# A change to a kernel

A Trainium2 kernel in raw Bass. Each change is traced through the code before it is run; then its result is given, and at the end why.

## The inputs

The reference program's inputs, by name, type and shape:

~~~text
x: float32 [8, 112, 112, 256]
L0_conv_w: float32 [8, 3, 3, 32, 32]
L0_conv_bias: float32 [256]
L1_conv_conv_w: float32 [256, 4]
L1_conv_conv_b: float32 [256]
L1_conv_w_i: float32 [8, 32, 32]
L1_conv_w_f: float32 [8, 32, 32]
L1_conv_w_z: float32 [8, 32, 32]
L1_conv_w_o: float32 [8, 32, 32]
L1_conv_R: float32 [8, 4, 32, 32]
L1_conv_b: float32 [8, 4, 32]
L1_conv_gn_w: float32 [256]
L2_conv_Wq: float32 [8, 256]
L2_conv_bq: float32 [8]
L2_conv_Wk: float32 [8, 256]
L2_conv_bk: float32 [8]
L2_conv_Wv: float32 [256, 256]
L2_conv_bv: float32 [256]
L2_conv_Wo: float32 [256, 256]
L2_conv_bo: float32 [256]
L3_conv_wg: float32 [3, 3, 256]
L3_conv_wg1: float32 [3, 3, 256]
L3_conv_g_gamma: float32 [256]
L3_conv_g_beta: float32 [256]
L3_conv_g_mean: float32 [256]
L3_conv_g_var: float32 [256]
L3_conv_g1_gamma: float32 [256]
L3_conv_g1_beta: float32 [256]
L3_conv_g1_mean: float32 [256]
L3_conv_g1_var: float32 [256]
L3_conv_out_gamma: float32 [256]
L3_conv_out_beta: float32 [256]
L3_conv_out_mean: float32 [256]
L3_conv_out_var: float32 [256]
~~~

## The kernel

This version passes the check below. Parts that the changes do not touch are left out, as marked.

~~~python
from contextlib import ExitStack
import numpy as np
import concourse.bass as bass
from concourse import mybir
F32 = mybir.dt.float32
F16 = mybir.dt.float16
BF16 = mybir.dt.bfloat16
ACT = mybir.ActivationFunctionType
ALU = mybir.AluOpType
AX = mybir.AxisListType
P = 128
NH = 8
DH = 32
GROUP = 8
ROWS = 4
SLOTS = 4
EPS_GN = 1e-5
TAPS = 9
KT = 4
GATES = ((0, -1.0), (1, -1.0), (2, -2.0), (3, -1.0))
PRE = 1024.0
HS = 32.0
CAP = 1.0e17
# ... lines 24 to 30 stand in the diff
DT = 0.2
EPS_BN = 1e-3
class Chain:
    def __init__(self, eng, sem, base=0):
        self.eng, self.sem, self.base, self.n = eng, sem, base, 0
    def link(self, ins):
        self.n += 1
        ins.then_inc(self.sem, 1)
        self.eng.wait_ge(self.sem, self.base + self.n)
def wait_apart(eng, k, sem, value):
    eng.wait_ge(sem, value)
    eng.sem_inc(k["passed"], 1)
def dims(x):
    b, h, w, c = x.shape
    return b, h, w, c
def consts(nc, ctx):
    def sb(name, shape, dt=F32):
        return ctx.enter_context(nc.sbuf_tensor(name, shape, dt))
    k = {}
    k["ident"] = sb("ident", [P, P])
    k["mean8"] = sb("mean8", [P, P])
    k["ones"] = sb("ones", [P, P])
    k["zeros"] = sb("zeros", [P, 130])
    made = ctx.enter_context(nc.semaphore("consts_made"))
    k["passed"] = ctx.enter_context(nc.semaphore("waits_passed"))
    with nc.Block() as block:
        @block.gpsimd
        def _(pool):
# ... lines 59 to 71 left out
class Norm:
    LINKS = 11
    def __init__(self, nc, ctx, name, nstat):
        sb = lambda n, s: ctx.enter_context(nc.sbuf_tensor(f"{name}_{n}", s, F32))
# ... lines 76 to 83 left out
        self.ps = ctx.enter_context(nc.psum_tensor(f"{name}_ps", [P, 512], F32))
        s = lambda n: ctx.enter_context(nc.semaphore(f"{name}_{n}"))
        self.chan_ready, self.group_ready, self.var_ready, self.rstd_ready = map(
            s, ("chan_ready", "group_ready", "var_ready", "rstd_ready"))
    def vector(self, v, c, u, scale, shift, mean=None):
# ... lines 89 to 92 left out
        c.link(v.tensor_copy(self.gm[:], self.ps[:, 0:2]))
        c.link(v.tensor_tensor(self.t[:], self.gm[:, 0:1], self.gm[:, 0:1], ALU.mult))
        c.link(v.tensor_tensor(self.var[:], self.gm[:, 1:2], self.t[:], ALU.subtract))
# ... lines 96 to 100 left out
        c.link(v.tensor_tensor(scale, self.r[:], self.t[:], ALU.mult))
        c.link(v.tensor_tensor(self.t[:], self.gm[:, 0:1], scale, ALU.mult))
        c.link(v.tensor_scalar(shift, self.t[:], -1.0, None, ALU.mult))
    def tensor(self, pe, u, mean8):
        pe.wait_ge(self.chan_ready, u + 1)
        pe.matmul(self.ps[:, 0:2], mean8[:], self.mv[:], start=True, stop=True).then_inc(self.group_ready, 1)
    def scalar(self, act, u):
        act.wait_ge(self.var_ready, u + 1)
        act.activation(self.lnv[:], self.var[:], ACT.Ln).then_inc(self.rstd_ready, 1)
        act.wait_ge(self.rstd_ready, 2 * u + 1)
        act.activation(self.r[:], self.lnv[:], ACT.Exp, scale=-0.5).then_inc(self.rstd_ready, 1)
def layer0(nc, k, x, conv_w, conv_bias, w1, b1, y1, xn_d, xc_d):
    B, H, W, C = dims(x)
    T = H * W
    NG = H // ROWS
    N = ROWS * W
    WP = W + 2
    ctx = ExitStack()
    with ctx:
        sb = lambda n, s, d=F32: ctx.enter_context(nc.sbuf_tensor(n, s, d))
        sem = lambda n: ctx.enter_context(nc.semaphore(n))
# ... lines 122 to 125 left out
        bias = sb("l0_bias", [P, 2])
# ... lines 127 to 129 left out
        xn = sb("l0_xn", [P, KT - 1 + T])
# ... lines 131 to 135 left out
        xc = sb("l0_xc", [P, 2, N])
        psT = [ctx.enter_context(nc.psum_tensor(f"l0_psT{i}", [P, 512], F32)) for i in range(2)]
        psC = [ctx.enter_context(nc.psum_tensor(f"l0_psC{i}", [P, 512], F32)) for i in range(2)]
# ... lines 139 to 150 left out
        block = ctx.enter_context(nc.Block())
        @block.sync
        def _(sp):
# ... lines 154 to 158 left out
            sp.dma_start(bias[:], conv_bias.rearrange("(h p) -> p h", p=P), allow_slow_non_contiguous=True).then_inc(w_loaded, 16)
            sp.dma_start(cwt[:], w1.rearrange("(h p) k -> p h k", p=P)).then_inc(w_loaded, 16)
            sp.dma_start(cbt[:], b1.rearrange("(h p) -> p h", p=P), allow_slow_non_contiguous=True).then_inc(w_loaded, 16)
            for free in (y_stored, xn_stored, *xc_out):
                sp.sem_inc(free, 16)
            with sp.Fori(0, B) as b:
                for hf in range(2):
# ... lines 166 to 175 left out
                    sp.dma_start(xn_d[hf, b, :, 0:T], xn[:, KT - 1:KT - 1 + T]).then_inc(xn_stored, 16)
                    with sp.Fori(0, NG // 2) as j:
                        for s in range(2):
                            sp.wait_ge(xc_done, u * NG + j * 2 + (s + 3))
                            sp.dma_start(xc_d[hf, b, :, bass.ds((j * 2 + s) * N, N)], xc[:, s]).then_inc(xc_out[s], 16)
            for d in (xn_d, xc_d):
                for hf in range(2):
                    sp.dma_start(d[hf, :, :, T:T + NSTEP].rearrange("b p t -> p b t"),
                                 k["zeros"][:, 0:B * NSTEP].rearrange("p (b t) -> p b t", t=NSTEP)).then_inc(padded, 16)
            sp.wait_ge(padded, 64)
            sp.wait_ge(y_stored, 16 + 16 * 2 * B)
            sp.wait_ge(xn_stored, 16 + 16 * 2 * B)
            for s in range(2):
                sp.wait_ge(xc_out[s], 16 + 16 * B * NG)
        @block.tensor
        def _(pe):
            pe.sem_inc(turned, SLOTS)
# ... lines 193 to 219 left out
        def _(act):
            act.preload_act_table_set("natural_log_exp_and_others")
            act.sem_inc(copied, 2)
            with act.Fori(0, B) as b:
                for hf in range(2):
# ... lines 225 to 235 left out
                    with act.Fori(0, NG) as g:
                        act.activation(xn[:, bass.ds(g * N + (KT - 1), N)], y[:, bass.ds(g * N, N)], ACT.Identity,
                                       scale=aff[:, 2:3], bias=aff[:, 3:4]).then_inc(xn_done, 1)
                    with act.Fori(0, NG // 2) as j:
                        for s in range(2):
                            q = u * NG + j * 2 + s
                            act.wait_ge(acc_done, 2 * q + 1)
                            act.activation(sg[:, s], acc[:, s], ACT.Exp, scale=-1.0).then_inc(sig_step, 1)
                            act.wait_ge(acc_done, 2 * q + 2)
                            act.activation(sg[:, s], sg[:, s], ACT.Ln, bias=1.0).then_inc(sig_step, 1)
                            act.wait_ge(sig_step, q * 3 + 2)
                            act.activation(sg[:, s], sg[:, s], ACT.Exp, scale=-1.0).then_inc(sig_step, 1)
        K = 2 * Norm.LINKS + 3 + 5 * NG
        @block.vector
        def _(v):
            v.sem_inc(added, 2)
            v.sem_inc(xc_done, 2)
            v.memset(xn[:, 0:KT - 1], 0.0).then_inc(head_zero, 1)
            v.wait_ge(head_zero, 1)
            v.wait_ge(w_loaded, 16 * LOADS)
            with v.Fori(0, B) as b:
                for hf in range(2):
                    u = b * 2 + hf
                    with v.Fori(0, NG // SLOTS) as j:
                        for s in range(SLOTS):
                            wait_apart(v, k, copied, u * NG + j * SLOTS + (s + 3))
                            v.bn_stats(n0.stat[:, bass.ds(j * SLOTS + s, 1), :],
                                       xp[:, bass.ds((j * SLOTS + s) * ROWS + 1, ROWS), 1:1 + W]).then_inc(counted, 1)
# ... lines 264 to 274 left out
                    c.link(v.tensor_tensor(cst[:], bias[:, hf:hf + 1], n0.ps[:, 4:5], ALU.subtract))
                    wait_apart(v, k, y_stored, u * 16 + 16)
                    wait_apart(v, k, xn_stored, u * 16 + 16)
                    with v.Fori(0, NG // 2) as j:
                        for s in range(2):
                            v.wait_ge(conv_done, u * NG + j * 2 + (s + 1))
                            yt = y[:, bass.ds((j * 2 + s) * N, N)]
                            v.scalar_tensor_tensor(yt.rearrange("p (r w) -> p r w", w=W),
                                                   psC[s][:, 0:N].rearrange("p (r w) -> p r w", w=W), cst[:],
                                                   xp[:, bass.ds((j * 2 + s) * ROWS + 1, ROWS), 1:1 + W],
                                                   ALU.add, ALU.add).then_inc(added, 1)
                            wait_apart(v, k, added, u * NG + j * 2 + (s + 3))
                            v.bn_stats(n1.stat[:, bass.ds(j * 2 + s, 1), :], yt).then_inc(dve, 1)
# ... lines 288 to 290 left out
                    v.sem_inc(y_whole, 1)
                    c0 = c.n
                    with v.Fori(0, NG // 2) as j:
                        for s in range(2):
# ... lines 295 to 297 left out
                            at = lambda t: xn[:, bass.ds((j * 2 + s) * N + t, N)]
                            a = acc[:, s]
                            ci.link(v.tensor_scalar(a, at(0), cwt[:, hf, 0:1], cbt[:, hf:hf + 1], ALU.mult, ALU.add))
                            ci.link(v.scalar_tensor_tensor(a, at(1), cwt[:, hf, 1:2], a, ALU.mult, ALU.add))
                            ci.link(v.scalar_tensor_tensor(a, at(2), cwt[:, hf, 2:3], a, ALU.mult, ALU.add))
                            ci.link(v.scalar_tensor_tensor(a, at(3), cwt[:, hf, 3:4], a, ALU.mult, ALU.add))
                            v.sem_inc(acc_done, 1)
                            v.wait_ge(sig_step, q * 3 + 1)
                            v.tensor_scalar(sg[:, s], sg[:, s], CAP, None, ALU.min).then_inc(acc_done, 1)
                            v.wait_ge(sig_step, q * 3 + 3)
                            v.wait_ge(xc_out[s], u * (8 * NG) + j * 16 + 16)
                            v.tensor_tensor(xc[:, s], a, sg[:, s], ALU.mult).then_inc(xc_done, 1)
# ... lines 310 to 312 left out
        def _(pool):
            pool.memset(wbd[:], 0.0).then_inc(w_zero, 1)
def chunk_steps(T):
    return max(t for t in range(BODY, 129, BODY) if T % (2 * t) == 0)
def layer1_weights(nc, k, ctx, w_gates, R, bias):
    sb = lambda n, s, d=F32: ctx.enter_context(nc.sbuf_tensor(n, s, d))
    wt = sb("l1_wt", [P, 8, P])
    r_hi = sb("l1_r_hi", [P, 8, P], F16)
    r_lo = sb("l1_r_lo", [P, 8, P], F16)
    b_rows = sb("l1_b_rows", [3, 4, 2, 4, DH], BF16)
    one_rows = sb("l1_one_rows", [3, NSTEP * 8], BF16)
    own = ExitStack()
    with own:
        sbo = lambda n, s, d=F32: own.enter_context(nc.sbuf_tensor(n, s, d))
        sem = lambda n: own.enter_context(nc.semaphore(n))
# ... lines 328 to 333 left out
        ps = [own.enter_context(nc.psum_tensor(f"l1w_ps{i}", [P, 512], F32)) for i in range(2)]
        zeroed, loaded, turned, taken, dve = map(sem, ("l1w_zeroed", "l1w_loaded", "l1w_turned", "l1w_taken", "l1w_dve"))
        block = own.enter_context(nc.Block())
        n_loads = 2 * 8 * 4 + 1
        @block.gpsimd
        def _(pool):
            pool.memset(nat[:], 0.0).then_inc(zeroed, 1)
        @block.sync
        def _(sp):
            sp.wait_ge(zeroed, 1)
            for kind in range(2):
                for g, (gi, _) in enumerate(GATES):
                    for hf in range(2):
                        for n in range(4):
                            src = w_gates[g][4 * hf + n] if kind == 0 else R[4 * hf + n, gi]
                            sp.dma_start(nat[32 * n:32 * n + 32, kind, 2 * g + hf, 32 * n:32 * n + 32],
                                         src).then_inc(loaded, 16)
            sp.dma_start(b3[:].rearrange("p a b c d -> p (a b c d)"),
                         bias.rearrange("n g i -> (n g i)").partition_broadcast(3)).then_inc(loaded, 16)
        @block.tensor
        def _(pe):
            pe.wait_ge(loaded, 16 * n_loads)
            for q in range(16):
                if q >= 2:
                    pe.wait_ge(taken, q - 1)
                pe.transpose(ps[q % 2][:, 0:P], nat[:, q // 8, q % 8], k["ident"][:]).then_inc(turned, 1)
        @block.vector
        def _(v):
            c = Chain(v, dve)
            for q in range(16):
                v.wait_ge(turned, q + 1)
                f = GATES[q % 8 // 2][1] * PRE
                if q < 8:
                    v.tensor_scalar(wt[:, q], ps[q % 2][:, 0:P], f, None, ALU.mult).then_inc(taken, 1)
                else:
                    v.tensor_scalar(rt[:, q % 8], ps[q % 2][:, 0:P], f / HS, None, ALU.mult).then_inc(taken, 1)
            v.wait_ge(taken, 16)
            c.link(v.tensor_copy(r_hi[:], rt[:]))
            c.link(v.tensor_tensor(r_lo[:], rt[:], r_hi[:], ALU.subtract))
            v.wait_ge(loaded, 16 * n_loads)
            for g, (gi, f) in enumerate(GATES):
                c.link(v.tensor_scalar(bs[:, g], b3[:, :, :, gi], f * PRE, None, ALU.mult))
            c.link(v.tensor_copy(piece[0][:], bs[:]))
            c.link(v.tensor_tensor(rest[:], bs[:], piece[0][:], ALU.subtract))
            c.link(v.tensor_copy(piece[1][:], rest[:]))
            c.link(v.tensor_tensor(rest[:], rest[:], piece[1][:], ALU.subtract))
            c.link(v.tensor_copy(piece[2][:], rest[:]))
            flat = lambda t: t[:].rearrange("p a b c d -> p (a b c d)")
            c.link(v.tensor_scalar(flat(rest), flat(piece[0]), k["ident"][0:3, 0:1], None, ALU.mult))
            c.link(v.scalar_tensor_tensor(flat(rest), flat(piece[1]), k["ident"][0:3, 1:2], flat(rest), ALU.mult, ALU.add))
            c.link(v.scalar_tensor_tensor(flat(b_rows), flat(piece[2]), k["ident"][0:3, 2:3], flat(rest), ALU.mult, ALU.add))
            c.link(v.memset(one_rows[:], 1.0))
    return wt, r_hi, r_lo, b_rows, one_rows
def layer1_scan(nc, k, weights, xn_d, xc_d, h_d, T):
    B = xn_d.shape[1]
    wt, r_hi, r_lo, b_rows, one_rows = weights
    TC = chunk_steps(T)
# ... lines 391 to 396 stand in the diff
        sem = lambda n: ctx.enter_context(nc.semaphore(n))
# ... lines 398 to 422 stand in the diff
                    sp.dma_start(dst[par][:, hf], src[hf, :, :, bass.ds(c * TC, TC + NSTEP)]
                                 .rearrange("b p t -> p b t")).then_inc(x_in[par], 16)
        def store(sp, c, par):
            for hf in range(2):
                sp.dma_start(h_d[hf, :, :, bass.ds(c * TC, TC)].rearrange("b p t -> p b t"),
                             hs[par][:, hf * B:hf * B + B]).then_inc(h_out[par], 16)
        @block.sync
        def _(sp):
            for par in range(2):
                load(sp, par, par)
                sp.sem_inc(h_out[par], 32)
            if NPAIR > 1:
                with sp.Fori(0, NPAIR - 1) as i:
                    for par in range(2):
                        sp.wait_ge(h_chunk, i * 2 + (par + 1))
                        store(sp, i * 2 + par, par)
                        sp.wait_ge(x_read, i * 2 + (par + 1))
                        load(sp, i * 2 + (par + 2), par)
            for par in range(2):
                sp.wait_ge(h_chunk, 2 * NPAIR - 1 + par)
                store(sp, 2 * NPAIR - 2 + par, par)
            for par in range(2):
# ... lines 445 to 488 stand in the diff
            act.preload_act_table_set("natural_log_exp_and_others")
# ... lines 490 to 519 stand in the diff
                for par in range(2):
                    wait_apart(v, k, h_out[par], i * 32 + 32)
                    with v.Fori(0, NB) as j:
# ... lines 523 to 573 stand in the diff
    sb = lambda n, s, d=F32: ctx.enter_context(nc.sbuf_tensor(n, s, d))
    c2 = dict(
        wqk=sb("l2_wqk", [P, 2, 2 * NH]), wv=sb("l2_wv", [P, 2, 2 * P]), wo=sb("l2_wo", [P, 2, 2 * P]),
        bq=sb("l2_bq", [NH, 1]), bk=sb("l2_bk", [1, NH]), bv=sb("l2_bv", [P, 2]), bo=sb("l2_bo", [1, 2 * P]),
        gw=sb("l1_gw", [P, 2]), head=sb("l2_head", [P, 2, ROWS, NH]), mean32=sb("l1_mean32", [P, P]),
        cen=sb("l1_cen", [P, P]), eps=sb("l1_eps", [P, 1]))
    own = ExitStack()
    with own:
        sbo = lambda n, s, d=F32: own.enter_context(nc.sbuf_tensor(n, s, d))
        sem = lambda n: own.enter_context(nc.semaphore(n))
        qk_nat = sbo("l2_qk_nat", [2 * NH, 2 * P])
        v_nat = sbo("l2_v_nat", [P, 2, 2 * P])
        o_nat = sbo("l2_o_nat", [P, 2, 2 * P])
        ps = [own.enter_context(nc.psum_tensor(f"l2w_ps{i}", [P, 512], F32)) for i in range(2)]
        loaded, small, turned, taken, made, dve = map(
            sem, ("l2w_loaded", "l2w_small", "l2w_turned", "l2w_taken", "l2w_made", "l2w_dve"))
        jobs = [(qk_nat[:, h * P:h * P + P], 2 * NH, c2["wqk"][:, h]) for h in range(2)]
        for nat, dst in ((v_nat, c2["wv"]), (o_nat, c2["wo"])):
            jobs += [(nat[:, fo, ci * P:ci * P + P], P, dst[:, ci, fo * P:fo * P + P])
                     for ci in range(2) for fo in range(2)]
        block = own.enter_context(nc.Block())
        @block.sync
        def _(sp):
            sp.dma_start(qk_nat[0:NH], a["L2_conv_Wq"]).then_inc(loaded, 16)
# ... lines 598 to 600 left out
            sp.dma_start(c2["bq"][:], a["L2_conv_bq"].rearrange("(h o) -> h o", o=1)).then_inc(small, 16)
            sp.dma_start(c2["bk"][:], a["L2_conv_bk"].rearrange("(o h) -> o h", o=1)).then_inc(small, 16)
            sp.dma_start(c2["bo"][:], a["L2_conv_bo"].rearrange("(o h) -> o h", o=1)).then_inc(small, 16)
            sp.dma_start(c2["bv"][:], a["L2_conv_bv"].rearrange("(t p) -> p t", p=P),
                         allow_slow_non_contiguous=True).then_inc(small, 16)
            sp.dma_start(c2["gw"][:], a["L1_conv_gn_w"].rearrange("(t p) -> p t", p=P),
                         allow_slow_non_contiguous=True).then_inc(small, 16)
            sp.wait_ge(small, 80)
        @block.gpsimd
        def _(pool):
# ... lines 611 to 620 left out
        def _(pe):
            pe.wait_ge(loaded, 64)
            for q, (src, rows, _) in enumerate(jobs):
                if q >= 2:
                    pe.wait_ge(taken, q - 1)
                pe.transpose(ps[q % 2][:, 0:rows], src, k["ident"][0:rows, 0:rows]).then_inc(turned, 1)
        @block.vector
        def _(v):
            for q, (_, rows, dst) in enumerate(jobs):
                v.wait_ge(turned, q + 1)
                v.tensor_copy(dst, ps[q % 2][:, 0:rows]).then_inc(taken, 1)
            v.wait_ge(made, 15)
            c = Chain(v, dve)
            c.link(v.tensor_tensor(c2["cen"][:], k["ident"][:], c2["mean32"][:], ALU.subtract))
            c.link(v.tensor_scalar(c2["cen"][:], c2["cen"][:], 1.0 / HS, None, ALU.mult))
    return c2
def layer12(nc, k, c2, y1, h_d, y3_d, ab_d, H, W):
    B = y1.shape[1]
    T = H * W
    NG = H // ROWS
    N = ROWS * W
    C = 2 * P
    R8 = ROWS * NH
    ctx = ExitStack()
    with ctx:
        sb = lambda n, s, d=F32: ctx.enter_context(nc.sbuf_tensor(n, s, d))
        sem = lambda n: ctx.enter_context(nc.semaphore(n))
# ... lines 648 to 653 left out
        bank = [ctx.enter_context(nc.psum_tensor(f"c_bank{i}", [P, 512], F32)) for i in range(7)]
# ... lines 655 to 657 left out
        xn = sb("c_xn", [P, 2, N])
        xr = sb("c_xr", [P, 2, N])
        eq = sb("c_eq", [NH, N])
        rq = sb("c_rq", [NH, N])
# ... lines 662 to 680 left out
        centred, squared, averaged, rs_done, x2_done = map(
            sem, ("c_centred", "c_squared", "c_averaged", "c_rs_done", "c_x2_done"))
        dve, aff_done = sem("c_dve"), sem("c_aff_done")
        names = ("xn", "q", "k", "turned", "eq", "ek", "xt", "qp", "kp", "s", "sn", "ktvp", "ktv", "t", "tt",
# ... lines 685 to 687 left out
        y3_out, ab_ready, gl_ready, ab_out, acc_done = map(sem, ("c_y3_out", "c_ab_ready", "c_gl_ready", "c_ab_out", "c_acc_done"))
        block = ctx.enter_context(nc.Block())
        @block.sync
        def _(sp):
            sp.sem_inc(y3_out, 16)
            sp.sem_inc(ab_out, 16)
            with sp.Fori(0, B) as b:
                with sp.Fori(0, NG // 2) as j:
                    for s in range(2):
                        sp.wait_ge(x2_done, b * (2 * NG) + j * 4 + (2 * s + 2))
                        for dst, src in ((hin, h_d), (yin, y1)):
                            sp.dma_start(dst[s][:], src[:, b, :, bass.ds((j * 2 + s) * N, N)]
# ... lines 700 to 705 left out
                sp.dma_start(ab_d[bass.ds(b, 1)], ab[0:1]).then_inc(ab_out, 16)
            sp.wait_ge(y3_out, 16 + 16 * B * NG)
            sp.wait_ge(ab_out, 16 + 16 * B)
        @block.tensor
        def _(pe):
            with pe.Fori(0, B) as b:
# ... lines 712 to 725 left out
                with pe.Fori(0, NG) as g:
                    i = b * NG + g
                    pe.wait_ge(r["xn"], i * 2 + 2)
# ... lines 729 to 781 left out
        def _(act):
            act.preload_act_table_set("natural_log_exp_and_others")
            act.sem_inc(rs_done, 2)
            with act.Fori(0, B) as b:
                with act.Fori(0, NG // 2) as j:
                    for s in range(2):
                        e = b * (2 * NG) + j * 4 + 2 * s
                        act.wait_ge(x2_done, e + 2)
                        for hf in range(2):
                            act.wait_ge(centred, e + hf + 1)
                            act.activation(rs[s][:, hf], bank[hf][:, 0:N], ACT.Square).then_inc(squared, 1)
                            act.activation(dev[s][:, hf], bank[hf][:, 0:N], ACT.Copy)
                        for hf in range(2):
                            act.wait_ge(averaged, e + hf + 1)
                            act.activation(rs[s][:, hf], bank[2 + hf][:, 0:N], ACT.Ln, bias=c2["eps"][:]).then_inc(lnr, 1)
                            act.wait_ge(lnr, e + hf + 1)
                            act.activation(rs[s][:, hf], rs[s][:, hf], ACT.Exp, scale=-0.5).then_inc(rs_done, 1)
# ... lines 799 to 801 left out
                with act.Fori(0, NG) as g:
                    i = b * NG + g
                    for hf in range(2):
                        act.activation(xn[:, hf], x2[:, hf, bass.ds(g * N, N)], ACT.Identity,
                                       scale=aff[:, hf, 0:1], bias=aff[:, hf, 1:2]).then_inc(r["xn"], 1)
                        act.activation(xr[:, hf], x2[:, hf, bass.ds(g * N, N)], ACT.Copy)
                    act.wait_ge(r["q"], i + 1)
                    act.activation(eq[:], bank[0][0:NH, 0:N], ACT.Exp, bias=c2["bq"][:]).then_inc(r["eq"], 1)
                    act.wait_ge(r["k"], i + 1)
                    act.activation(ek[0:W], bank[1][0:W, 0:R8], ACT.Exp).then_inc(r["ek"], 1)
# ... lines 812 to 817 left out
                    for w in range(ROWS):
                        act.activation(tt[:, w], bank[5 + w // 2][0:NH, (w % 2) * C:(w % 2) * C + C], ACT.Copy,
                                       scale=mq[:, w:w + 1]).then_inc(r["tt"], 1)
# ... lines 821 to 827 left out
                act.activation(gl[:], gv[:], ACT.Ln).then_inc(gl_ready, 1)
                act.wait_ge(gl_ready, b * 2 + 1)
                act.activation(gr[:], gl[:], ACT.Exp, scale=-0.5).then_inc(gl_ready, 1)
# ... lines 831 to 833 left out
        def _(v):
            v.sem_inc(x2_done, 4)
            with v.Fori(0, B) as b:
                with v.Fori(0, NG // 2) as j:
                    for s in range(2):
                        for hf in range(2):
# ... lines 840 to 847 left out
                            v.bn_stats(stat[hf][:, bass.ds(j * 2 + s, 1), :], xo).then_inc(x2_done, 1)
# ... lines 849 to 854 left out
                v.sem_inc(aff_done, 1)
                c.link(v.memset(acc[:], 0.0))
                wait_apart(v, k, dve, c.base + c.n)
                with v.Fori(0, NG) as g:
# ... lines 859 to 865 left out
                    v.tensor_scalar(mq[:], qs[:], float(W), None, ALU.mult).then_inc(r["qp"], 1)
# ... lines 867 to 872 left out
                    v.tensor_tensor(sn[:, 1], bank[4][:, R8:2 * R8], rk[:], ALU.mult).then_inc(r["sn"], 1)
# ... lines 874 to 905 left out
                v.sem_inc(ab_ready, 1)
# ... lines 907 to 909 left out
PWC = 8
def layer3_table(nc, k, a, tab_d):
    C = 2 * P
    CW = C + 2 * HALO
    ctx = ExitStack()
    with ctx:
        sb = lambda n, s, d=F32: ctx.enter_context(nc.sbuf_tensor(n, s, d))
        sem = lambda n: ctx.enter_context(nc.semaphore(n))
        names = ("g", "g1", "out")
        par = {n: sb(f"t3_{n}", [TAPS, 4, C]) for n in names}
# ... lines 920 to 929 left out
        def _(sp):
            for n in names:
                for q, what in enumerate(("gamma", "beta", "mean", "var")):
                    sp.dma_start(par[n][:, q], a[f"L3_conv_{n}_{what}"].partition_broadcast(TAPS)).then_inc(loaded, 16)
# ... lines 934 to 936 left out
            for row, src in ((0, w["g"][:]), (TAPS, w["g1"][:]), (2 * TAPS, sh["g"][0:1]), (2 * TAPS + 1, sh["g1"][0:1]),
                             (2 * TAPS + 2, w["out"][0:1]), (2 * TAPS + 3, sh["out"][0:1])):
                sp.dma_start(tab_d[row:row + src.shape[0]], src).then_inc(stored, 16)
            sp.wait_ge(stored, 6 * 16)
        @block.scalar
        def _(act):
            act.preload_act_table_set("natural_log_exp_and_others")
            for q, n in enumerate(names):
                act.wait_ge(var_ready, q + 1)
                act.activation(l[n][:], par[n][:, 3], ACT.Ln).then_inc(ln_ready, 1)
                act.wait_ge(ln_ready, q + 1)
                act.activation(r[n][:], l[n][:], ACT.Exp, scale=-0.5).then_inc(rs_ready, 1)
        @block.vector
        def _(v):
# ... lines 951 to 953 left out
            for q, n in enumerate(names):
                v.tensor_scalar(par[n][:, 3], par[n][:, 3], EPS_BN, None, ALU.add).then_inc(var_ready, 1)
# ... lines 956 to 967 left out
            v.sem_inc(dve, 1000 - c.n)
def layer3(nc, k, tab_d, y3_d, ab_d, out):
    B, H, W, CW = y3_d.shape
    C = CW - 2 * HALO
# ... lines 972 to 974 left out
    ctx = ExitStack()
    with ctx:
        sb = lambda n, s, d=F32: ctx.enter_context(nc.sbuf_tensor(n, s, d))
        sem = lambda n: ctx.enter_context(nc.semaphore(n))
# ... lines 979 to 985 left out
        so = sb("d_so", [H, W, CE])
# ... lines 987 to 995 left out
        bank = [ctx.enter_context(nc.psum_tensor(f"d_bank{i}", [P, 512], F32)) for i in range(8)]
# ... lines 997 to 1015 left out
        def _(sp):
            for s in range(2):
                sp.sem_inc(res_out[s], 16)
            with sp.Fori(0, B) as b:
                with sp.Fori(0, NU) as n:
                    u = b * NU + n
                    sp.wait_ge(h_free, u + 1)
                    sp.dma_start(xh[:, 1:1 + W, :], y3_d[b, :, :, bass.ds(n * CB, CE)]).then_inc(x_in, 16)
                    sp.dma_start(tab[:, 0:N_TAB, :], tab_d[:, bass.ds(n * CB, CE)].partition_broadcast(H)).then_inc(x_in, 16)
                    sp.dma_start(tab[:, N_TAB:N_TAB + 2, :],
                                 ab_d[b, :, bass.ds(n * CB, CE)].partition_broadcast(H)).then_inc(x_in, 16)
# ... lines 1027 to 1034 left out
            for s in range(2):
                sp.wait_ge(res_out[s], 16 + 16 * (B * NU * NP_IT // 2))
        @block.tensor
        def _(pe):
# ... lines 1039 to 1078 left out
        def _(act):
            act.preload_act_table_set("natural_log_exp_and_others")
            act.sem_inc(sob_taken, 2)
# ... lines 1082 to 1084 left out
            with act.Fori(0, B * NU) as u:
                wait_apart(act, k, reflected, u + 1)
                with act.Fori(0, NPC // 2) as j:
                    for s in range(2):
                        q = u * NPC + j * 2 + s
                        act.wait_ge(sob_done, q + 1)
                        at = bass.ds((j * 2 + s) * PWC, PWC)
                        act.activation(bx[:, at, :], o(4 * s), ACT.Square, scale=0.5)
                        act.activation(by[:, at, :], o(4 * s + 1), ACT.Square, scale=0.5).then_inc(sob_taken, 1)
                with act.Fori(0, NPC // 2) as j:
                    for s in range(2):
# ... lines 1096 to 1098 left out
                        at = bass.ds((j * 2 + s) * PWC + 1, PWC)
# ... lines 1100 to 1113 left out
        def _(pool):
# ... lines 1115 to 1127 left out
            with pool.Fori(0, B * NU) as u:
# ... lines 1129 to 1144 left out
                for it in range(1, 6):
                    src = xh if it % 2 else gh
                    ch = slice(it, CE - it)
                    n = CE - 2 * it
                    with pool.Fori(0, NP_IT // 2) as j:
                        for s in range(2):
# ... lines 1151 to 1157 left out
                            own = q * 3
# ... lines 1159 to 1164 left out
        def _(v):
# ... lines 1166 to 1182 left out
            with v.Fori(0, B * NU) as u:
# ... lines 1184 to 1227 left out
                for it in range(1, 6):
                    src, dst = (xh, gh) if it % 2 else (gh, xh)
# ... lines 1230 to 1276 left out
def conv_stack(nc, a, out):
    x = a["x"]
    B, H, W, C = x.shape
    T = H * W
# ... lines 1281 to 1314 left out
~~~

## The check

Each version is built for the chip and then run in the instruction-level simulator with its race detector on. The run must end, and the outputs must be finite and agree with the reference within bounds. A version can fail by a data race, a semaphore race, a deadlock, NaN or inf, wrong values, a read of memory that it has not written, or a refusal by the build. The simulator fills memory that was never written with NaN and refuses most reads of bytes that still belong to an earlier tile.

## Change 1, to the kernel above

~~~diff
--- before.py
+++ after.py
@@ -24,7 +24,6 @@
 NSTEP = 8
 BODY = 2 * NSTEP
 LN_START = -80.0
-LN32 = float(np.log(HS))
 HALO = 5
 CB = 32
 CE = CB + 2 * HALO
@@ -391,6 +390,7 @@
     NB = TC // BODY
     NPAIR = T // (2 * TC)
     G = 2 * B
+    GI, GF, GZ, GO = range(4)
     ctx = ExitStack()
     with ctx:
         sb = lambda n, s, d=F32: ctx.enter_context(nc.sbuf_tensor(n, s, d))
@@ -398,25 +398,30 @@
         xn = [sb(f"sc_xn{i}", [P, 2, B, TC + NSTEP]) for i in range(2)]
         xc = [sb(f"sc_xc{i}", [P, 2, B, TC + NSTEP]) for i in range(2)]
         hs = [sb(f"sc_hs{i}", [P, G, TC]) for i in range(2)]
-        E = sb("sc_e", [P, 4 * G])
-        PQ = sb("sc_pq", [P, 4 * G])
-        lz = sb("sc_lz", [P, 2 * G])
-        Z = sb("sc_z", [P, 2 * G])
+        e_zo = sb("sc_e_zo", [P, 2 * G])
+        p_zo = sb("sc_p_zo", [P, 2 * G])
+        s_zo = sb("sc_s_zo", [P, 2 * G])
+        QF = sb("sc_qf", [P, 2 * G])
         LQ = sb("sc_lq", [P, 2 * G])
         small = lambda n, d=F32: sb("sc_" + n, [P, G], d)
-        rq, y, sr, w, sy, x1, u, LN, bn, v_, r1 = map(small, ("rq", "y", "sr", "w", "sy", "x1", "u", "ln", "bn", "v", "r1"))
+        e_f, dn, e_d, rq, y, sr, w, sy, x1, u, LN, bn, v_, r1 = map(
+            small, ("e_f", "dn", "e_d", "rq", "y", "sr", "w", "sy", "x1", "u", "ln", "bn", "v", "r1"))
         hh, hl = small("hh", F16), small("hl", F16)
-        ln32 = sb("sc_ln32", [P, 1])
-        ps = [ctx.enter_context(nc.psum_tensor(f"sc_ps{i}", [P, NSTEP, 4 * G], F32)) for i in range(2)]
+        banks = [[ctx.enter_context(nc.psum_tensor(f"sc_{n}{i}", [P, 512], F32)) for n in ("zo", "f", "i")]
+                 for i in range(2)]
+        at = {GZ: (0, 0, 2 * G), GO: (0, G, 2 * G), GF: (1, 0, G), GI: (2, 0, G)}
+        steps_of = lambda i, kind: banks[i][kind][:, 0:NSTEP * (2 * G if kind == 0 else G)].rearrange(
+            "p (t c) -> p t c", t=NSTEP)
         x_in = [sem(f"sc_x_in{i}") for i in range(2)]
         h_out = [sem(f"sc_h_out{i}") for i in range(2)]
         x_read, h_chunk = sem("sc_x_read"), sem("sc_h_chunk")
-        first = sem("sc_first")
-        pre_ready, e_ready, p_ready, q_ready, lz_ready, z_ready, l_ready, hh_ready, hl_ready, projected, dve = map(
-            sem, ("sc_pre_ready", "sc_e_ready", "sc_p_ready", "sc_q_ready", "sc_lz_ready", "sc_z_ready", "sc_l_ready",
-                  "sc_hh_ready", "sc_hl_ready", "sc_projected", "sc_dve"))
+        zo_ready, f_ready, i_ready, e_ready, dn_ready, q_ready, l_ready, hh_ready, hl_ready, dve = map(
+            sem, ("sc_zo_ready", "sc_f_ready", "sc_i_ready", "sc_e_ready", "sc_dn_ready", "sc_q_ready", "sc_l_ready",
+                  "sc_hh_ready", "sc_hl_ready", "sc_dve"))
         block = ctx.enter_context(nc.Block())
-        OWN = 13
+        D = {n: i + 1 for i, n in enumerate(
+            ("p_zo", "p_f", "s_zo", "y", "rq", "sr", "sy", "w", "bn", "u", "v", "ht", "r1", "x1", "LN"))}
+        OWN = len(D)
         def load(sp, c, par):
             for hf in range(2):
                 for src, dst in ((xn_d, xn), (xc_d, xc)):
@@ -445,44 +450,49 @@
                 sp.wait_ge(h_out[par], 32 + 32 * NPAIR)
         @block.tensor
         def _(pe):
-            def project(bank, q, par, t0):
-                hf = q % 2
-                src = (xc if q < 4 else xn)[par]
-                o = ps[bank][:, :, q * B:q * B + B]
-                pe.matmul(o, wt[:, q], src[:, hf, :, bass.ds(t0, NSTEP)].rearrange("p b t -> p t b"),
-                          start=(q == 0), stop=False, skip_group_check=True)
-                return pe.matmul(o, b_rows[:, q // 2, hf].rearrange("p n i -> p (n i)"),
+            def project(nxt, g, hf, par, t0):
+                src = (xc if g in (GI, GF) else xn)[par]
+                kind, col, _ = at[g]
+                o = steps_of(nxt, kind)[:, :, col + hf * B:col + hf * B + B]
+                pe.matmul(o, wt[:, 2 * g + hf], src[:, hf, :, bass.ds(t0, NSTEP)].rearrange("p b t -> p t b"),
+                          start=(col == 0 and hf == 0), stop=False, skip_group_check=True)
+                return pe.matmul(o, b_rows[:, g, hf].rearrange("p n i -> p (n i)"),
                                  one_rows[:].rearrange("p (t b) -> p t b", b=B),
                                  start=False, stop=False, skip_group_check=True)
             pe.wait_ge(x_in[0], 64)
-            for q in range(8):
-                m = project(0, q, 0, 0)
-            m.then_inc(first, 1)
+            turns = [(g, hf) for g in (GI, GF, GZ, GO) for hf in range(2)]
+            for g, hf in turns:
+                project(0, g, hf, 0, 0)
             with pe.Fori(0, NPAIR) as i:
                 for par in range(2):
                     wait_apart(pe, k, x_in[par], i * 64 + 64)
                     with pe.Fori(0, NB) as j:
                         for s in range(BODY):
                             bank, t = s // NSTEP, s % NSTEP
-                            o = lambda q: ps[bank][:, t, q * B:q * B + B]
+                            def recur(gates, part, h):
+                                for g in gates:
+                                    kind, col, _ = at[g]
+                                    for hf in range(2):
+                                        m = pe.matmul(steps_of(bank, kind)[:, t, col + hf * B:col + hf * B + B],
+                                                      part[:, 2 * g + hf], h[:, hf * B:hf * B + B],
+                                                      start=False, stop=(part is r_hi and h is hl), skip_group_check=True)
+                                return m
                             pe.wait_ge(hh_ready, s + 1)
-                            for part in (r_hi, r_lo):
-                                for q in range(8):
-                                    hf = q % 2
-                                    pe.matmul(o(q), part[:, q], hh[:, hf * B:hf * B + B], start=False, stop=False,
-                                              skip_group_check=True)
+                            recur((GZ, GO), r_hi, hh)
+                            recur((GZ, GO), r_lo, hh)
+                            recur((GF,), r_hi, hh)
                             pe.wait_ge(hl_ready, s + 1)
                             if s == BODY - 1:
                                 pe.sem_clear(hh_ready)
                                 pe.sem_clear(hl_ready)
-                            for q in range(8):
-                                hf = q % 2
-                                m = pe.matmul(o(q), r_hi[:, q], hl[:, hf * B:hf * B + B], start=False, stop=(q == 7),
-                                              skip_group_check=True)
-                            m.then_inc(pre_ready, 1)
-                            m = project(1 - bank, t, par, j * BODY + NSTEP * (1 + bank))
-                            if t == NSTEP - 1:
-                                m.then_inc(projected, 1)
+                            recur((GZ, GO), r_hi, hl).then_inc(zo_ready, 1)
+                            recur((GF,), r_lo, hh)
+                            recur((GF,), r_hi, hl).then_inc(f_ready, 1)
+                            recur((GI,), r_hi, hh)
+                            recur((GI,), r_lo, hh)
+                            recur((GI,), r_hi, hl).then_inc(i_ready, 1)
+                            g, hf = turns[t]
+                            project(1 - bank, g, hf, par, j * BODY + NSTEP * (1 + bank))
                     pe.drain().then_inc(x_read, 1)
         @block.scalar
         def _(act):
@@ -490,30 +500,25 @@
             with act.Fori(0, 2 * NPAIR * NB):
                 for s in range(BODY):
                     bank, t = s // NSTEP, s % NSTEP
-                    act.wait_ge(pre_ready, s + 1)
-                    if s == 0:
-                        for q in (p_ready, q_ready, lz_ready):
-                            act.sem_clear(q)
-                    act.activation(E[:], ps[bank][:, t], ACT.Exp, scale=1.0 / PRE).then_inc(e_ready, 1)
-                    act.wait_ge(p_ready, s + 1)
-                    act.activation(lz[:], PQ[:, 2 * G:4 * G], ACT.Ln).then_inc(lz_ready, 1)
-                    act.wait_ge(lz_ready, s + 1)
-                    act.activation(Z[:], lz[:], ACT.Exp, scale=-1.0, bias=ln32[:]).then_inc(z_ready, 1)
+                    act.wait_ge(zo_ready, s + 1)
+                    act.activation(e_zo[:], steps_of(bank, 0)[:, t], ACT.Exp, scale=1.0 / PRE).then_inc(e_ready, 1)
+                    act.wait_ge(f_ready, s + 1)
+                    if s == BODY - 1:
+                        act.sem_clear(zo_ready)
+                        act.sem_clear(f_ready)
+                    act.activation(e_f[:], steps_of(bank, 1)[:, t], ACT.Exp, scale=1.0 / PRE).then_inc(e_ready, 1)
+                    act.wait_ge(dn_ready, s + 1)
+                    act.activation(e_d[:], dn[:], ACT.Exp, scale=1.0 / PRE).then_inc(e_ready, 1)
                     act.wait_ge(q_ready, s + 1)
-                    if s == BODY - 1:
-                        act.sem_clear(pre_ready)
-                    act.activation(LQ[:], PQ[:, 0:2 * G], ACT.Ln).then_inc(l_ready, 1)
+                    act.activation(LQ[:], QF[:], ACT.Ln).then_inc(l_ready, 1)
         @block.vector
         def _(v):
             v.memset(hh[:], 0.0).then_inc(dve, 1)
             v.memset(hl[:], 0.0).then_inc(dve, 1)
-            v.memset(r1[:], 1.0).then_inc(dve, 1)
+            v.memset(r1[:], HS).then_inc(dve, 1)
             v.memset(LN[:], LN_START * PRE).then_inc(dve, 1)
-            v.memset(ln32[:], LN32).then_inc(dve, 1)
-            v.wait_ge(dve, 5)
-            v.wait_ge(first, 1)
-            v.tensor_tensor(ps[0][:, 0, 0:G], ps[0][:, 0, 0:G], LN[:], ALU.add).then_inc(hh_ready, 1)
-            v.wait_ge(hh_ready, 1)
+            v.wait_ge(dve, 4)
+            v.sem_inc(hh_ready, 1)
             v.sem_inc(hl_ready, 1)
             v.sem_clear(dve)
             with v.Fori(0, NPAIR) as i:
@@ -523,51 +528,54 @@
                         for s in range(BODY):
                             bank, t = s // NSTEP, s % NSTEP
                             own = s * OWN
-                            done = lambda n: v.wait_ge(dve, own + n)
-                            v.wait_ge(e_ready, s + 1)
+                            done = lambda n: v.wait_ge(dve, own + D[n])
+                            sz, so, Q, pf = s_zo[:, 0:G], s_zo[:, G:2 * G], QF[:, 0:G], QF[:, G:2 * G]
+                            v.wait_ge(e_ready, 3 * s + 1)
+                            v.tensor_scalar(p_zo[:], e_zo[:], CAP, 1.0, ALU.min, ALU.add).then_inc(dve, 1)
+                            v.wait_ge(i_ready, s + 1)
                             if s:
-                                done(0)
-                            v.tensor_scalar(PQ[:, G:4 * G], E[:, G:4 * G], CAP, 1.0, ALU.min, ALU.add).then_inc(p_ready, 1)
-                            v.scalar_tensor_tensor(bn[:], ps[bank][:, t, 0:G], 40.0 * PRE, LN[:],
-                                                   ALU.min, ALU.subtract).then_inc(dve, 1)
-                            v.wait_ge(p_ready, s + 1)
-                            v.scalar_tensor_tensor(PQ[:, 0:G], E[:, 0:G], CAP, PQ[:, G:2 * G],
-                                                   ALU.min, ALU.add).then_inc(q_ready, 1)
+                                v.wait_ge(dve, own)
+                            v.tensor_tensor(dn[:], steps_of(bank, 2)[:, t], LN[:], ALU.add).then_inc(dn_ready, 1)
+                            v.wait_ge(e_ready, 3 * s + 2)
+                            v.tensor_scalar(pf, e_f[:], CAP, 1.0, ALU.min, ALU.add).then_inc(dve, 1)
+                            done("p_zo")
+                            v.reciprocal(s_zo[:], p_zo[:]).then_inc(dve, 1)
+                            v.wait_ge(e_ready, 3 * s + 3)
+                            done("p_f")
+                            v.scalar_tensor_tensor(Q, e_d[:], CAP, pf, ALU.min, ALU.add).then_inc(q_ready, 1)
+                            done("s_zo")
+                            v.scalar_tensor_tensor(y[:], sz, 2.0 * HS, r1[:], ALU.mult, ALU.subtract).then_inc(dve, 1)
                             v.wait_ge(q_ready, s + 1)
-                            v.reciprocal(rq[:], PQ[:, 0:G]).then_inc(dve, 1)
-                            v.wait_ge(z_ready, s + 1)
-                            v.scalar_tensor_tensor(y[:], Z[:, 0:G], 2.0 / HS, r1[:], ALU.mult, ALU.subtract).then_inc(dve, 1)
-                            v.scalar_tensor_tensor(sr[:], r1[:], -1.0, Z[:, G:2 * G], ALU.add, ALU.mult).then_inc(dve, 1)
-                            done(2)
-                            v.tensor_tensor(w[:], rq[:], PQ[:, G:2 * G], ALU.mult).then_inc(dve, 1)
-                            done(3)
-                            v.tensor_tensor(sy[:], y[:], Z[:, G:2 * G], ALU.mult).then_inc(dve, 1)
-                            v.wait_ge(l_ready, s + 1)
-                            v.tensor_tensor(x1[:], LQ[:, 0:G], LQ[:, G:2 * G], ALU.subtract).then_inc(dve, 1)
-                            done(6)
+                            v.reciprocal(rq[:], Q).then_inc(dve, 1)
+                            v.scalar_tensor_tensor(sr[:], r1[:], -HS, so, ALU.add, ALU.mult).then_inc(dve, 1)
+                            done("y")
+                            v.tensor_tensor(sy[:], y[:], so, ALU.mult).then_inc(dve, 1)
+                            done("rq")
+                            v.tensor_tensor(w[:], rq[:], pf, ALU.mult).then_inc(dve, 1)
+                            v.wait_ge(dn_ready, s + 1)
+                            v.scalar_tensor_tensor(bn[:], dn[:], 40.0 * PRE, LN[:], ALU.min, ALU.subtract).then_inc(dve, 1)
+                            done("w")
                             v.tensor_tensor(u[:], w[:], sy[:], ALU.mult).then_inc(dve, 1)
-                            done(7)
-                            v.scalar_tensor_tensor(LN[:], x1[:], PRE, bn[:], ALU.mult, ALU.subtract).then_inc(dve, 1)
-                            done(9)
-                            nb, nt = ((s + 1) % BODY) // NSTEP, (t + 1) % NSTEP
+                            v.tensor_tensor(v_[:], w[:], y[:], ALU.mult).then_inc(dve, 1)
                             if s == BODY - 1:
-                                for q in (e_ready, z_ready, l_ready):
-                                    v.sem_clear(q)
-                                v.wait_ge(projected, 2)
-                                v.sem_clear(projected)
-                            elif s == NSTEP - 1:
-                                v.wait_ge(projected, 1)
-                            nxt = ps[nb][:, nt, 0:G]
-                            v.tensor_tensor(nxt, nxt, LN[:], ALU.add).then_inc(dve, 1)
+                                v.sem_clear(e_ready)
+                                v.sem_clear(i_ready)
+                            done("u")
                             v.tensor_tensor(hh[:], u[:], sr[:], ALU.add).then_inc(hh_ready, 1)
                             ht = hs[par][:, :, bass.ds(j * BODY + s, 1)].rearrange("p g t -> p (g t)")
                             v.tensor_tensor(ht, u[:], sr[:], ALU.add).then_inc(dve, 1)
-                            done(11)
+                            done("v")
+                            v.tensor_tensor(r1[:], r1[:], v_[:], ALU.add).then_inc(dve, 1)
+                            done("ht")
                             v.tensor_tensor(hl[:], ht, hh[:], ALU.subtract).then_inc(hl_ready, 1)
-                            v.tensor_tensor(v_[:], w[:], y[:], ALU.mult).then_inc(dve, 1)
-                            done(12)
-                            v.tensor_tensor(r1[:], r1[:], v_[:], ALU.add).then_inc(dve, 1)
-                        done(OWN)
+                            v.wait_ge(l_ready, s + 1)
+                            if s == BODY - 1:
+                                for q in (dn_ready, q_ready, l_ready):
+                                    v.sem_clear(q)
+                            v.tensor_tensor(x1[:], LQ[:, 0:G], LQ[:, G:2 * G], ALU.subtract).then_inc(dve, 1)
+                            done("x1")
+                            v.scalar_tensor_tensor(LN[:], x1[:], PRE, bn[:], ALU.mult, ALU.subtract).then_inc(dve, 1)
+                        v.wait_ge(dve, BODY * OWN)
                         v.sem_clear(dve)
                     v.sem_inc(h_chunk, 1)
 def layer2_consts(nc, k, ctx, a):
~~~

### Trace

1. The diff, in order.
 - `LN32` is deleted. `GI, GF, GZ, GO` become 0..3.
 - SBUF: `E`, `PQ`, `lz`, `Z`, `ln32` go; `e_zo`, `p_zo`, `s_zo`, `QF`, `e_f`, `dn`, `e_d` come.
 - PSUM: two `ps` tensors become six `[P, 512]` banks, (zo, f, i) twice.
 - Semaphores: `first`, `pre_ready`, `p_ready`, `lz_ready`, `z_ready`, `projected` go; `zo_ready`, `f_ready`, `i_ready`, `dn_ready` come. `OWN` becomes 15.
 - Tensor: `project` is spread over three banks; `recur` is split by gate.
 - Scalar: four activations per step, with new clears.
 - Vector: new start, order, waits and clears.

2. Space and shapes. `one_rows` holds `NSTEP * 8`, so B = 8 and G = 16. zo uses 8*32 = 256 columns, f and i use 128 each, all within 512. Six banks of 2 KiB fit in eight. SBUF growth is a few hundred bytes. The `dn` instruction takes one PSUM input plus `LN` in SBUF, which is legal for VectorE.

3. Do start flags wipe live sums? `start=(col == 0 and hf == 0)` fires for GI, GF and GZ at hf 0, each the first projection into its own bank in `turns` order. GO has col 16 and comes after GZ in bank zo, so its bits are clear and it overwrites; its bias matmul then accumulates. The Trainium skill's PSUM page gives this rule: the starting matmul clears the bank's bits, and later ones overwrite where the bit is clear. At s = 8, `project(0, GI, 0, ...)` clears set 0, whose last reader was step 7. Data is sound.

4. Do an engine and PE meet in one bank? At step s ACT reads zo while PE writes f and i, or the other set. The next zo write needs `hh_ready` s+2, which follows `e_ready` 3s+3 on the vector side, hence e_zo and e_f are complete. The i bank is read by `dn`, whose `dn_ready` precedes e_d and so also precedes hh. The last projection at s = 7 and step 8's matmuls share a set but are PE writes in program order. No vector write into PSUM remains, so `projected` is not missed.

5. Arithmetic. Before, Z = HS/p, y = 2Z/HS - r1, sr = (r1-1)Z. Now s = 1/p, y = 2*HS*s - r1 with r1 starting at HS, and sr = (r1-HS)*so. u, v and r1 carry the factor HS, and h = u+sr is unchanged. `dn` is psum i plus LN, the same quantity the old code put in the bank, including the first step with `LN_START * PRE`. Q, pf, x1 and bn agree. Weight index `2*g+hf` matches the old q.

6. Vector counts. `dve` increments in code order: p_zo 1, p_f 2, s_zo 3, y 4, rq 5, sr 6, sy 7, w 8, bn 9, u 10, v 11, ht 12, r1 13, x1 14, LN 15. This agrees with `D`; the body total is 240 = `BODY * OWN`. Operands: w waits rq, u waits w (sy is lower), hh waits u (sr lower), r1 waits v, hl waits ht, and hh was issued earlier on the strict FIFO. `dn` waits `own` for LN; at s = 0 the 240 wait or the initial 4 covers it. QF is rewritten only after `l_ready` of the previous step. LQ is rewritten after the next `q_ready`, behind x1. These close.

7. Clears by PE and ACT. PE clears `hh_ready` and `hl_ready` at s = 15 before its last zo increment, and vector's step 15 increments need that zo. ACT clears `zo_ready` and `f_ready` after `f_ready` 16 and before e_f; the next PE increments need hh, which needs e_f. Both are ordered.

8. Vector's early clears. `e_ready` and `i_ready` are cleared at s = 15 after their values 48 and 16 were awaited, and before `hh_ready` is raised. The next increments of both, by ACT and PE, depend on that hh. Ordered.

9. Vector's late clears. After `hl` is issued the code runs `v.wait_ge(l_ready, s + 1)` and then, at s = 15, clears `(dn_ready, q_ready, l_ready)`. Can ACT in the next body reach `act.wait_ge(dn_ready, s + 1)` with s = 0 before this clear?
 ACT's path after LQ of step 15: wait `zo_ready` 1, e_zo, wait `f_ready` 1, e_f, wait `dn_ready` 1. The first two waits need PE's step 0.
 PE needs `hh_ready` 1 and `hl_ready` 1. Both come from instructions vector issues before the clears, and neither increment carries anything about the clears behind them. No e_zo or e_f of the new body waits for vector.
 So the path to ACT's `dn_ready >= 1` contains no edge from `v.sem_clear(dn_ready)`. At that moment `dn_ready` may still read 16 from the old body.

10. Could `l_ready` supply the edge? It orders ACT's old waits before the clear, the opposite direction to the one required. Could ACT's own order supply it? ACT clears none of these now, whereas the old code cleared `p_ready`, `q_ready` and `lz_ready` on ACT itself at s = 0, ahead of its waits. That protection has gone.
 With the stale 16, ACT would compute e_d from the old `dn`, and the `q_ready >= 1` wait could pass on its old 16 likewise, letting LQ read old QF and raise `l_ready` around its clear.

11. Likely timing: `l_ready` 16 is normally complete by then, and the clear follows hl's issue at once, while ACT must still await PE's matmuls. Simulated values would probably be right, and no hang is expected. The ordering is missing nonetheless, on every schedule, at the first crossing from step 15 to the next body's step 0, provided a second body exists; `NPAIR` and two parities guarantee at least two.

12. Forecast. Data paths, banks, counts and arithmetic hold. The fault met first is the clear of `dn_ready` by vector, unordered with ACT's next-body wait on it, with `q_ready` behind it. Stale data would only be the consequence. The race detector should report a semaphore race.

Verdict before the run: it fails with a semaphore race (chance of passing: 10 in 100).

### Result

The version failed with a semaphore race.

~~~text
SemaphoreRace: Activation (I-3443) waits for semaphore $150 sc_dn_ready >= 1 but is not ordered after DVE (I-4282) (cleared it to 0), which can make it false again: on hardware the wait may pass before that, after it, or never.
~~~

## Trying a fix

Step 9 found it: Activation's I-3443 is the body-start wait `sc_dn_ready >= 1` on semaphore $150; DVE's I-4282 is the late `v.sem_clear`. `q_ready` shares the slip. ACT must clear both after `zo_ready` 1 and before e_zo, as it formerly cleared `p_ready`; `l_ready` can stay.

~~~diff
--- before.py
+++ after.py
@@ -502,4 +502,7 @@
                     bank, t = s // NSTEP, s % NSTEP
                     act.wait_ge(zo_ready, s + 1)
+                    if s == 0:
+                        act.sem_clear(dn_ready)
+                        act.sem_clear(q_ready)
                     act.activation(e_zo[:], steps_of(bank, 0)[:, t], ACT.Exp, scale=1.0 / PRE).then_inc(e_ready, 1)
                     act.wait_ge(f_ready, s + 1)
@@ -571,6 +574,5 @@
                             v.wait_ge(l_ready, s + 1)
                             if s == BODY - 1:
-                                for q in (dn_ready, q_ready, l_ready):
-                                    v.sem_clear(q)
+                                v.sem_clear(l_ready)
                             v.tensor_tensor(x1[:], LQ[:, 0:G], LQ[:, G:2 * G], ALU.subtract).then_inc(dve, 1)
                             done("x1")
~~~

Vector's last waits on both counts precede `hh_ready`, which leads through PE to `zo_ready` 1 and the new clears. Vector's next increments follow `e_ready` 1, raised after them. ACT's `l_ready` increment needs a fresh `q_ready`, so it follows vector's clear. The new risk is ACT clearing counts that vector also waits on; that is ordered both ways. A hidden second fault elsewhere in the new step order weighs more. Chance of passing: 87 in 100.

The patched version passed the check.

The pass confirms that the printed order satisfies the detector; the patched version was not run on a chip. It cures the fault and gives up nothing of the new step order, moving two clears per body from vector to ACT. "ACT must clear both" is too strong: vector could clear `dn_ready` before `hh`, and `q_ready` there too after awaiting `l_ready` 16. No run tested either hunk alone, nor the `q_ready` part alone.

## Why change 1 failed

The rule comes from the message: a wait and a clear that can make it false again must be ordered, and the next body's wait belongs after the clear. Before the change ACT cleared `q_ready` itself, ahead of its own waits, so program order protected them. On a chip nothing printed forbids ACT from passing on the stale 16 and reading old `dn`; PE's matmuls and two activations give the clear a head start, so whether harm occurs is unclear and not run.

The trace in hindsight. The forecast was right, and by the right cause. Steps 9 and 10 decided it: the first found the unordered clear, and the second correctly rejected `l_ready` as the edge.

Step 2 is false in "SBUF growth is a few hundred bytes": 12G + 1 columns go and 11G come, so with G = 16, 193 become 176, a net 68 bytes fewer before padding.

Step 3 is false in "clears set 0": the start flag of `project(0, GI, 0, ...)` clears only the bits of the i bank. The f and zo banks of set 0 get their own starts at s = 10 and s = 12. All three come after step 7, so the step's conclusion stands.

Step 9 is too broad in "No e_zo or e_f of the new body waits for vector": both wait through PE on `hh` and `hl`, though not on the clears.

The result settles the missing `dn_ready` order. The same gap for `q_ready` was not reported separately, and the patched version does not have it. Step 11's timing remains a guess, not run.

To carry over. When a change moves semaphore clears in a loop that reuses counts from 1, trace from each clear to the other engine's first wait of the next trip. The clear must come before that wait, either in the waiting engine's own program or ahead of an increment, of another semaphore, that this engine needs, directly or through others, before it can reach the wait; a wait on that engine's last old result orders only the old waits.
